# A change to a kernel

A Trainium2 kernel in Tile for eight cores. Each change is traced through the code before it is run; then its result is given, and at the end why.

## The inputs

From the reference program:

~~~python
kernel_name = 'mk_sandwich_d1_jaxref_r4_ea11cb'
~~~

The reference program's inputs, by name, type and shape, before any split over the cores:

~~~text
L0_attn_x: bfloat16 [4, 2048, 256]
L0_attn_weight_qkv: bfloat16 [256, 768]
L0_attn_out_w: bfloat16 [256, 256]
L0_attn_out_b: bfloat16 [256]
L0_ffn_W_r: bfloat16 [256, 256]
L0_ffn_W_k: bfloat16 [256, 256]
L0_ffn_W_v: bfloat16 [256, 256]
L0_ffn_mu_r: bfloat16 [256]
L0_ffn_mu_k: bfloat16 [256]
~~~

## The kernel

This version passes the check below.

~~~python
import numpy as np
import concourse.bass as bass
from concourse import mybir
from concourse.libnrt import PhysicalAddress, get_dma_mask_from_physical, logical_to_physical_core_id
F32 = mybir.dt.float32
BF16 = mybir.dt.bfloat16
I32 = mybir.dt.int32
ACT = mybir.ActivationFunctionType
ALU = mybir.AluOpType
AX = mybir.AxisListType
PE, DVE, POOL, ACTE, SP = (mybir.EngineType.PE, mybir.EngineType.DVE, mybir.EngineType.Pool,
                           mybir.EngineType.Activation, mybir.EngineType.SP)
def input_shard_spec():
    return {"L0_attn_x": (("core_a", "core_b"), "hbm", None)}
def route(arm, target):
    base = arm.logical - arm.logical % 8
    odd = arm.node_id_4 & 1
    src = logical_to_physical_core_id(arm.logical, odd, trn_type="TRN2")
    dst = logical_to_physical_core_id(base + target, odd, trn_type="TRN2")
    return PhysicalAddress.from_phys(dst).pnc, arm.pa.rid, get_dma_mask_from_physical(src, dst)
def engines(mask):
    return bin(mask).count("1")
KEYS = {
    'st16a': 58.9, 'mv16a': 47, 'st10a': 53.2, 'st12a': 61.7, 'st13a': 62.5, 'wT0a': 59, 'wT3a': -99,
    'vo6a': -129.5, 'q0a': -93.8, 'q2a': -130, 'acc1b': 24, 'acc1c': 3, 's24a': 23.5, 'acc2c': -1002.1,
    's29a': 27.5, 's30a': 12.5, 'b0a': -998.8, 'k0a': 22.5, 'k1b': 27, 'k2b': 27, 'r2b': -1004.6, 'v2a': 17.5,
    'y2a': 17.5,
}
class Plan:
    LATENCY = {(PE, PE): 0.0, (DVE, DVE): 0.127, (ACTE, ACTE): 0.153, (POOL, DVE): 0.08, (POOL, POOL): 0.1}
    def __init__(self, slots, free, keys, patience):
        self.keys, self.patience, self.counts = keys, patience, {}
        self.slots = {tag: [None] * n for tag, n in slots.items()}
        self.free = dict(free)
        self.ops, self.writers, self.users, self.tags = [], {}, {}, {}
    def given(self, t, *names):
        for name in names:
            self.writers[name] = [dict(eng=None, end=t)]
    def op(self, eng, dur, key, fn, r=(), w=(), new=None, lag=0.0, other=None):
        o = dict(ways=[(eng, dur, fn)] + ([other] if other else []), key=key, new=new, lag=lag, end=None, n=len(self.ops),
                 deps=[d for name in r for d in self.writers[name]])
        if new:
            self.tags[new[0]] = new[1]
            w = tuple(w) + (new[0],)
        for name in w:
            self.writers.setdefault(name, []).append(o)
        if w:
            name = w[0] if isinstance(w[0], str) else "%s%s" % w[0]
            self.counts[name] = self.counts.get(name, -1) + 1
            o["label"] = name + "abcdefgh"[self.counts[name]]
            o["key"] = self.keys.get(o["label"], key)
        for name in set(r) | set(w):
            if name in self.tags:
                self.users.setdefault(name, []).append(o)
        self.ops.append(o)
    def ready(self, o, eng):
        t = self.free.get(eng, 0.0)
        for d in o["deps"]:
            if d["end"] is None:
                return None
            gap = 0.0 if d["eng"] is None else self.LATENCY.get((d["eng"], eng), 0.2 if d["eng"] == PE else 0.16)
            t = max(t, d["end"] + o["lag"] + gap)
        if o["new"]:
            for d in self.users.get(self.slots[o["new"][1]][0], ()):
                if d["end"] is None:
                    return None
                t = max(t, d["end"] + (0.0 if d["eng"] == eng else 0.16))
        return t
    def emit(self):
        todo, done = self.ops, []
        self.ops = []
        while todo:
            cands = []
            for o in todo:
                ways = [(t + way[1], t, way) for way in o["ways"] for t in (self.ready(o, way[0]),) if t is not None]
                if ways:
                    cands.append(min(ways, key=lambda v: v[:2]) + (o,))
            _, first, way, f = min(cands, key=lambda c: (c[1], c[3]["key"]))
            on_pe, others, margin = self.patience[0]
            limit = first + (on_pe if way[0] == PE else others) * way[1]
            _, start, way, o = min((c for c in cands if c[2][0] == way[0] and
                                    (c[1] <= first or c[1] < limit and c[3]["key"] < f["key"] - margin)),
                                   key=lambda c: (c[3]["key"], c[3]["n"]))
            o["eng"], o["start"], o["end"], o["fn"] = way[0], start, start + way[1], way[2]
            self.free[o["eng"]] = o["end"]
            if o["new"]:
                q = self.slots[o["new"][1]]
                q.pop(0)
                q.append(o["new"][0])
            todo.remove(o)
            done.append(o)
        self.patience = self.patience[1:]
        for o in sorted(done, key=lambda o: o["start"]):
            o["fn"]()
def kernel(tc, ins, outs):
    nc = tc.nc
    x = ins["L0_attn_x"]
    out = outs[0]
    EPS = 1e-5
    ORDER = [4, 5, 6, 7, 0, 1, 2, 3]
    Q_LIMIT = 3.0
    UNIT = 2.0 ** -10
    eps_col = [207.0 / 4096.0]
    eps_col.append(round((256.0 * EPS - eps_col[0] ** 2) ** 0.5 * 2 ** 14) / 2 ** 14)
    with (
        tc.sbuf_pool(name="sb", bufs=1) as sb,
        tc.sbuf_pool(name="wk", bufs=8) as wk,
        tc.sbuf_pool(name="pp", bufs=6) as pp,
        tc.psum_pool(name="ps", bufs=2) as ps,
        tc.psum_pool(name="pm", bufs=4) as pm,
    ):
        xk_o = sb.tile([128, 2, 8, 128], BF16, name="xk_o")
        xk_p = sb.tile([128, 2, 8, 128], BF16, name="xk_p")
        v_o = sb.tile([128, 8, 258], BF16, name="v_o")
        v_p = sb.tile([128, 8, 258], BF16, name="v_p")
        bnd = sb.tile([128, 256], BF16, name="bnd")
        group = {j: 5 if j == 6 else j for j in range(8)}
        recv = {j: sb.tile([128, 8, 2 if j == 5 else 1, 256], BF16, name="recv%d" % j) for j in set(group.values())}
        y_out = {j: sb.tile([128, 2 if j == 5 else 1, 256], BF16, name="y%d" % j) for j in set(group.values())}
        x_sb = sb.tile([128, 8, 256], BF16, name="x_sb")
        wqkv = sb.tile([128, 2, 768], BF16, name="wqkv")
        wo = sb.tile([128, 2, 256], BF16, name="wo")
        wf = sb.tile([128, 3, 2, 256], BF16, name="wf")
        b_t = sb.tile([128, 2, 128], BF16, name="b_t")
        mu_bf = sb.tile([128, 2, 2], BF16, name="mu_bf")
        mu = sb.tile([128, 2, 2], F32, name="mu")
        nu = sb.tile([128, 2, 2], F32, name="nu")
        warm = sb.tile([128, 512], BF16, name="warm")
        ident = sb.tile([128, 128], BF16, name="ident")
        drop = sb.tile([128, 2, 256], BF16, name="drop")
        drop_k = sb.tile([128, 2, 256], BF16, name="drop_k")
        cent = sb.tile([128, 2, 256], BF16, name="cent")
        sign = sb.tile([128, 2], BF16, name="sign")
        mu_bc = sb.tile([128, 2, 2, 128], BF16, name="mu_bc")
        sel = sb.tile([128, 128], BF16, name="sel")
        ones = sb.tile([128, 128], BF16, name="ones")
        mhalf = sb.tile([128, 16], F32, name="mhalf")
        xn = sb.tile([128, 8, 256], BF16, name="xn")
        mv1 = sb.tile([128, 8, 2], F32, name="mv1")
        rs1 = sb.tile([128, 8], F32, name="rs1")
        wT = sb.tile([128, 4, 2, 256], BF16, name="wT")
        G = sb.tile([128, 2, 256], BF16, name="G")
        Wvo = sb.tile([128, 2, 256], BF16, name="Wvo")
        QgT = sb.tile([128, 2, 8, 128], BF16, name="QgT")
        wfT = sb.tile([128, 3, 2, 256], BF16, name="wfT")
        wmix = sb.tile([128, 2, 2, 2, 256], BF16, name="wmix")
        x1 = sb.tile([128, 8, 256], BF16, name="x1")
        xn1T = sb.tile([128, 2, 9, 128], BF16, name="xn1T")
        xr = x[0].rearrange("(p j) c -> p j c", j=8)
        wqkv_d = ins["L0_attn_weight_qkv"].rearrange("(a p) d -> p a d", p=128)
        nc.sync.dma_start(out=x_sb[:, 4:6, :], in_=xr[:, 4:6, :])
        nc.scalar.dma_start(out=wqkv[:, :, 0:512], in_=wqkv_d[:, :, 0:512])
        nc.sync.dma_start(out=x_sb[:, 6:8, :], in_=xr[:, 6:8, :])
        nc.sync.dma_start(out=x_sb[:, 0:4, :], in_=xr[:, 0:4, :])
        nc.scalar.dma_start(out=wqkv[:, :, 512:768], in_=wqkv_d[:, :, 512:768])
        nc.scalar.dma_start(out=wo[:], in_=ins["L0_attn_out_w"].rearrange("(a p) d -> p a d", p=128))
        nc.gpsimd.memset(b_t[:], 0.0)
        nc.gpsimd.memset(mhalf[:], -0.5)
        nc.gpsimd.memset(xn[:, :, 255:256], UNIT)
        nc.gpsimd.memset(v_o[:, :, 256:257], eps_col[0])
        nc.gpsimd.memset(v_o[:, :, 257:258], eps_col[1])
        with nc.allow_non_contiguous_dma(reason="small vectors, one element per partition"):
            nc.sync.dma_start(out=b_t[:, :, 127:128], in_=ins["L0_attn_out_b"].rearrange("(a p o) -> p a o", p=128, o=1))
            nc.sync.dma_start(out=mu_bf[:, 0, :], in_=ins["L0_ffn_mu_r"].rearrange("(a p) -> p a", p=128))
            nc.sync.dma_start(out=mu_bf[:, 1, :], in_=ins["L0_ffn_mu_k"].rearrange("(a p) -> p a", p=128))
        for i, n in enumerate(("L0_ffn_W_r", "L0_ffn_W_k", "L0_ffn_W_v")):
            nc.sync.dma_start(out=wf[:, i], in_=ins[n].rearrange("(a p) d -> p a d", p=128))
        pid = nc.sync.partition_id()
        manual = tc.manual_schedule(engines={PE, DVE, POOL, ACTE, SP})
        manual.__enter__()
        nc.vector.memset(warm[:], 0.0)
        nc.vector.memset(drop[:], 0.0)
        nc.vector.memset(ident[:], 0.0)
        nc.vector.memset(bnd[0:1, :], 0.0)
        nc.vector.memset(cent[:], -1.0 / 256.0)
        nc.vector.memset(ones[:], 1.0)
        nc.vector.memset(sel[:], 0.0)
        def diagonal(ap, n, fill):
            nc.gpsimd.affine_select(out=ap, in_=ap, compare_op=ALU.not_equal, fill=fill, base=0,
                                    pattern=[[-1, n]], channel_multiplier=1)
        diagonal(drop[:, 0, 0:128], 128, 1.0)
        diagonal(drop[:, 1, 128:255], 127, 1.0)
        nc.gpsimd.affine_select(out=drop[:, 1, 0:255], in_=drop[:, 1, 0:255], compare_op=ALU.not_equal, fill=-1.0,
                                base=-127, pattern=[[0, 255]], channel_multiplier=1)
        diagonal(ident[:], 128, 1.0)
        nc.vector.tensor_copy(out=drop_k[:], in_=drop[:])
        nc.vector.memset(drop_k[:, :, 255:256], 1.0 / 16.0)
        def last_row(ap, fill):
            nc.gpsimd.affine_select(out=ap, in_=ap, compare_op=ALU.not_equal, fill=fill, base=-127, pattern=[[0, 1]],
                                    channel_multiplier=1)
        last_row(drop_k[:, 1, 255:256], -255.0 / 16.0)
        nc.gpsimd.memset(sign[:], 1.0)
        last_row(sign[:, 1:2], -1.0 + 2.0 ** -8)
        wps = pm.tile([128, 512], F32, name="warm_ps", tag="m")
        for _ in range(6):
            nc.tensor.matmul(wps[:], lhsT=warm[:, 0:128], rhs=warm[:], start=True, stop=True)
        cc_ctx = tc.collective(replica_groups=[list(range(8))],
                               shared_outs=[xk_p[:], v_p[:], bnd[0:1, :]] + [r[:] for r in recv.values()], sems=12)
        cc = cc_ctx.__enter__()
        s_xk, s_v, s_bnd, *s_out = cc.sems
        def pow_half(dst, var, n):
            nc.gpsimd.tensor_tensor(out=dst, in0=var, in1=mhalf[:, :n], op=ALU.pow)
        plan = Plan({"s": 2, "acc": 2, "m": 4}, {PE: 3.3, DVE: 2.3, ACTE: 3.6, POOL: 3.7},
                    KEYS, [(0.3, 0.0, 0.4), (0.3, 0.0, 5.0)])
        op = plan.op
        T = {}
        for t, names in ((2.38, ("x4", "x5")), (3.32, ("w0", "w1")), (3.65, ("x6", "x7")), (4.1, ("w2",)),
                         (4.86, ("x0", "x1", "x2", "x3")), (5.3, ("w3",)), (5.5, ("b_t",)), (7.0, ("wf",))):
            plan.given(t, *names)
        def psum(name, shape, dtype=F32):
            T[name] = (pm if plan.tags[name] == "m" else ps).tile(shape, dtype, name=name[0] + "_ps", tag=plan.tags[name])
            return T[name]
        def chain(dst, terms, start=True, stop=True):
            for i, (l, r) in enumerate(terms):
                nc.tensor.matmul(dst, lhsT=l, rhs=r, start=(start and i == 0), stop=(stop and i == len(terms) - 1))
        def keys(g, k):
            return (xk_o, v_o, (4, 0)[g] + k) if g < 2 else (xk_p, v_p, (4, 0)[g - 2] + k)
        def scores(i, t, g):
            for k in range(4):
                xk, _, kt = keys(g, k)
                chain(T["s", i][:, k, :], [(xk[:, c, kt, :], QgT[:, c, t, :]) for c in range(2)])
        def qk(i, t, g):
            psum(("s", i), [128, 4, 128])
            scores(i, t, g)
        def evacuate(key, dst, name, scale=1.0, eng=None, w=(), dve_time=0.598):
            def on_act():
                nc.scalar.activation(out=dst, in_=T[name][:], func=ACT.Copy, scale=scale)
            def on_dve():
                nc.vector.tensor_scalar(dst, T[name][:], scale, None, ALU.mult)
            act, dve = (ACTE, 0.478, on_act), (DVE, dve_time, on_dve)
            op(*(dve if eng == DVE else act)[:2], key, (dve if eng == DVE else act)[2], r=[name], w=w,
               other=dve if eng is None else None)
        def stats1(p0, key):
            def bn(p):
                T["st1", p] = wk.tile([128, 6], F32, name="st1")
                nc.vector.bn_stats(out=T["st1", p][:], in_=x_sb[:, p, :])
            def ve():
                T["ve1", p0] = wk.tile([128, 2], F32, name="ve1")
                nc.vector.tensor_scalar(T["ve1", p0][:], mv1[:, p0:p0 + 2, 1], EPS, None, ALU.add)
            for p in (p0, p0 + 1):
                op(DVE, 0.335, key, lambda p=p: bn(p), r=["x%d" % p], w=[("st1", p)])
            for p in (p0, p0 + 1):
                op(DVE, 0.075, key - 30, lambda p=p: nc.vector.bn_aggr(out=mv1[:, p, :], in_=T["st1", p][:]), r=[("st1", p)],
                   w=[("mv1", p0)])
            op(DVE, 0.07, key - 30, ve, r=[("mv1", p0)], w=[("ve1", p0)])
            op(POOL, 0.664, key, lambda: pow_half(rs1[:, p0:p0 + 2], T["ve1", p0][:], 2), r=[("ve1", p0)], w=[("rs1", p0)])
            for p in (p0, p0 + 1):
                op(DVE, 0.256, key, lambda p=p: nc.vector.tensor_scalar(xn[:, p, 0:255], x_sb[:, p, 0:255], mv1[:, p, 0:1],
                                                                        rs1[:, p:p + 1], ALU.subtract, ALU.mult),
                   r=[("rs1", p0)], w=[("xn", p0)])
        def xT(p0, key):
            def transposes():
                pt = psum(("xt", p0), [128, 2, 2, 128], BF16)
                for p in range(2):
                    for c in range(2):
                        nc.tensor.transpose(out=pt[:, c, p, :], in_=xn[:, p0 + p, c * 128:(c + 1) * 128], identity=ident[:])
            op(PE, 0.264, key, transposes, r=[("xn", p0)], new=(("xt", p0), "m"))
            evacuate(key, xk_o[:, :, p0:p0 + 2, :], ("xt", p0), w=[("xk", p0), "xk"], dve_time=0.331)
        def weight_T(i, src, rhs, tag, key, r):
            def mm():
                pt = psum(("wT", i), [128, 2, 256])
                for k in range(2):
                    chain(pt[:, k, :], [(src[:, a, k * 128:(k + 1) * 128], rhs[:, a, :]) for a in range(2)])
            op(PE, (0.85, 0.85, 0.43, 0.43)[i], key, mm, r=r, new=(("wT", i), tag))
            evacuate(key, wT[:, i], ("wT", i), eng=ACTE if i < 2 else None, w=[("w", i)])
        def contract_d(dst, name, i0, i1, scale, bias, key, r=()):
            def mm():
                pt = psum((name, 0), [128, 2, 256])
                for a in range(2):
                    chain(pt[:, a, :], [(wT[:, i0, d, a * 128:(a + 1) * 128], wT[:, i1, d, :]) for d in range(2)],
                          stop=not (bias and a == 1))
                if bias:
                    chain(pt[:, 1, :], [(b_t[:, e, :], cent[:, e, :]) for e in range(2)], start=False)
            op(PE, 0.43 + 0.27 * bias, key, mm, r=[("w", i0), ("w", i1)] + list(r), new=((name, 0), "m"))
            evacuate(key, dst[:], (name, 0), scale, w=[name])
        def qg(p0, key):
            def mm():
                qp = psum(("q", p0), [128, 2, 2, 128])
                for c2 in range(2):
                    chain(qp[:, c2], [(G[:, c1, c2 * 128:(c2 + 1) * 128], xk_o[:, c1, p0:p0 + 2, :]) for c1 in range(2)])
            op(PE, 0.524, key, mm, r=[("xk", p0), "G"], new=(("q", p0), "m"))
            evacuate(key, QgT[:, :, p0:p0 + 2, :], ("q", p0), w=[("Q", p0)])
        def guard(p0, key, eng, e, dur):
            def square():
                T["sq1", p0] = wk.tile([128, 2, 2, 128], BF16, name="q_sq")
                eng.tensor_tensor(out=T["sq1", p0][:], in0=QgT[:, :, p0:p0 + 2, :], in1=QgT[:, :, p0:p0 + 2, :], op=ALU.mult)
            def norm():
                n_ps = psum(("n", 0), [128, 8]) if first else T["n", 0]
                for t in range(2):
                    chain(n_ps[:, p0 + t:p0 + t + 1], [(T["sq1", p0][:, c, t, :], sign[:, c:c + 1]) for c in range(2)])
            first = p0 == 4
            op(e, dur, key, square, r=[("Q", p0)], w=[("sq1", p0)])
            if first:
                op(PE, 0.09, key, norm, r=[("sq1", p0)], new=(("n", 0), "acc"))
            else:
                op(PE, 0.09, key, norm, r=[("sq1", p0), ("n", 0)], w=[("n", 0)])
        def vproj(p0, tag, key, eng=None):
            def mm():
                vp = psum(("vo", p0), [128, 2, 256])
                for p in range(2):
                    chain(vp[:, p, :], [(xk_o[:, c, p0 + p, :], Wvo[:, c, :]) for c in range(2)])
            op(PE, 0.524, key, mm, r=[("xk", p0), "Wvo"], new=(("vo", p0), tag))
            evacuate(key, v_o[:, p0:p0 + 2, 0:256], ("vo", p0), eng=eng, w=["v"])
        def exchange(dst, src, sem):
            for arm in tc.SwitchCoreId([POOL], n=512):
                pnc, rid, mask = route(arm, arm.logical % 8 ^ 1)
                cc.remote_dma(dst, src, remote_sem=sem, pid=pnc, routing_id=rid, dma_engine_mask=mask)
                cc.wait_inc(sem, engines(mask), acquire=[dst])
        def wf_T(i):
            def mm():
                pt = psum(("wf", i), [128, 2, 256], BF16)
                for a in range(2):
                    for k in range(2):
                        nc.tensor.transpose(out=pt[:, k, a * 128:(a + 1) * 128], in_=wf[:, i, a, k * 128:(k + 1) * 128],
                                            identity=ident[:])
            op(PE, 0.264, 1.5 + i, mm, r=["wf"], new=(("wf", i), "m"))
            evacuate(1.5 + i, wfT[:, i], ("wf", i), w=["wfT%d" % i], dve_time=0.331)
        def centre():
            for a in range(2):
                diagonal(cent[:, a, a * 128:(a + 1) * 128], 128, 255.0 / 256.0)
        def scale_bias():
            nc.gpsimd.tensor_scalar(b_t[:, :, 127], b_t[:, :, 127], 1.0 / UNIT, 0.0, ALU.mult, ALU.add)
        def worst():
            T["n_max"] = sb.tile([128, 1], F32, name="n_max")
            nc.vector.tensor_reduce(out=T["n_max"][:], in_=T["n", 0][:], axis=AX.X, op=ALU.max)
        def compare():
            T["over"] = sb.tile([128, 1], BF16, name="over")
            nc.vector.tensor_scalar(T["over"][:], T["n_max"][:], Q_LIMIT, None, ALU.is_gt)
        def count():
            chain(psum(("o", 0), [128, 1])[0:1, :], [(T["over"][:], ones[:, 0:1])])
        flag = sb.tile([1, 1], I32, name="flag")
        op(POOL, 0.48, -98, centre, w=["cent"])
        op(POOL, 0.16, -90, scale_bias, r=["b_t"], w=["b_t"])
        for i, p0 in enumerate((4, 6, 0, 2)):
            stats1(p0, -100 + i)
            xT(p0, -50 + i)
        weight_T(0, wqkv[:, :, 0:256], drop, "s", -60, ["w0"])
        weight_T(1, wqkv[:, :, 256:512], drop_k, "s", -60, ["w1"])
        contract_d(G, "G", 0, 1, 1.0 / 16.0, False, -55)
        weight_T(2, wqkv[:, :, 512:768], drop, "acc", 45, ["w2"])
        weight_T(3, wo, cent, "acc", 46, ["w3", "cent"])
        contract_d(Wvo, "Wvo", 2, 3, 1.0, True, 47, r=["b_t"])
        for i, p0 in enumerate((4, 6, 0, 2)):
            qg(p0, -45 + i)
            guard(p0, i, nc.vector, DVE, 0.335)
            vproj(p0, "m", 60 + i)
        op(POOL, 0.4, -50, lambda: exchange(xk_p[:], xk_o[:], s_xk), r=["xk"])
        op(POOL, 0.4, 9, lambda: exchange(v_p[:], v_o[:], s_v), r=["v"])
        op(DVE, 0.075, -40, worst, r=[("n", 0)], w=["n_max"])
        op(DVE, 0.07, -40, compare, r=["n_max"], w=["over"])
        op(PE, 0.05, -40, count, r=["over"], new=(("o", 0), "acc"))
        op(DVE, 0.065, -40, lambda: nc.vector.tensor_copy(out=flag[:], in_=T["o", 0][0:1, :]), r=[("o", 0)], w=["flag"])
        for i in range(2):
            op(PE, 0.53, 70 + i, lambda i=i: qk(i, 4, i), r=["xk", ("Q", 4)], new=(("s", i), "s"))
        plan.emit()
        taken = max(plan.writers["flag"][-1]["end"] + 0.82, plan.free[PE] + 0.3)
        plan.free.update({e: max(plan.free[e], taken + (0.15 if e == ACTE else 0.0)) for e in (PE, DVE, ACTE)})
        unsafe = nc.values_load(flag[0:1, 0:1], engines=[PE, DVE], min_val=0, max_val=128,
                                skip_runtime_bounds_check_because="a count of at most 128 partitions")
        with tc.If(unsafe > 0):
            for t in range(8):
                mx = wk.tile([128, 4], F32, name="mx")
                for g in range(4):
                    s_ps = ps.tile([128, 4, 128], F32, name="f_ps", tag="acc")
                    xk = (xk_o, xk_p)[g // 2]
                    for c in range(2):
                        nc.tensor.matmul(s_ps[:], lhsT=QgT[:, c, t, :], rhs=xk[:, c, 4 * (g % 2):4 * (g % 2) + 4, :],
                                         start=(c == 0), stop=(c == 1))
                    nc.vector.tensor_reduce(out=mx[:, g:g + 1], in_=s_ps[:], axis=AX.XY, op=ALU.max)
                m1 = wk.tile([128, 1], F32, name="m1")
                nc.vector.tensor_reduce(out=m1[:], in_=mx[:], axis=AX.X, op=ALU.max)
                nc.vector.tensor_scalar(sel[:, 127:128], m1[:], -1.0 / UNIT, None, ALU.mult)
                m_ps = ps.tile([128, 128], F32, name="m_ps", tag="acc")
                nc.tensor.matmul(m_ps[:], lhsT=sel[:], rhs=ident[:], start=True, stop=True)
                nc.vector.tensor_tensor(out=QgT[:, 1, t, :], in0=QgT[:, 1, t, :], in1=m_ps[:], op=ALU.add)
            for i in range(2):
                scores(i, 4, i)
        of = out.rearrange("b s c -> (b s) c").rearrange("(r p j) c -> p r j c", r=8, p=128, j=8)
        LAST, FOLDED, LATE = -1000.0, (1, 2), 80.0
        def small(name):
            T[name] = wk.tile([128, 1], F32, name=name[0])
            return T[name]
        def work(name, shape):
            T[name] = wk.tile(shape, BF16, name=name[0])
            return T[name]
        def attention(i, t, g):
            def exp():
                T["p", i] = pp.tile([128, 4, 128], BF16, name="pT")
                nc.scalar.activation(out=T["p", i][:], in_=T["s", i][:], func=ACT.Exp)
            def pv():
                acc = psum(("acc", t), [128, 512]) if g == 0 else T["acc", t]
                for k in range(4):
                    _, v, kt = keys(g, k)
                    nc.tensor.matmul(acc[:, 0:258], lhsT=T["p", i][:, k, :], rhs=v[:, kt, 0:258],
                                     start=(g == 0 and k == 0), stop=(g == 3 and k == 3))
            if i > 1:
                op(PE, 0.53, i - 2.1, lambda: qk(i, t, g), new=(("s", i), "s"))
            op(ACTE, 0.478, i, exp, r=[("s", i)], w=[("p", i)])
            if g == 0:
                op(PE, 0.53, i, pv, r=[("p", i)], new=(("acc", t), "acc"))
            else:
                op(PE, 0.53, i, pv, r=[("p", i), ("acc", t)], w=[("acc", t)])
        def exchange_boundary():
            xn1 = T["xn1", 7]
            for arm in tc.SwitchCoreId([POOL], n=512):
                rank = arm.logical % 8
                if rank % 2 == 0:
                    pnc, rid, mask = route(arm, rank ^ 1)
                    cc.remote_dma(bnd[0:1, :], xn1[127:128, :], remote_sem=s_bnd, pid=pnc, routing_id=rid,
                                  dma_engine_mask=1)
                else:
                    cc.wait_inc(s_bnd, 1, acquire=[bnd[0:1, :]])
        def send(j0, n, sems, key):
            parts = 128 // len(sems)
            pieces = [(sem, slice(i * parts, (i + 1) * parts)) for i, sem in enumerate(sems)]
            def transfer():
                for arm in tc.SwitchCoreId([POOL], n=512):
                    rank = arm.logical % 8
                    if rank:
                        pnc, rid, mask = route(arm, 0)
                        for sem, p in pieces:
                            cc.remote_dma(recv[j0][p, rank], y_out[j0][p], remote_sem=sem, pid=pnc,
                                          routing_id=rid, dma_engine_mask=mask)
                    else:
                        base = arm.logical - rank
                        odd = arm.node_id_4 & 1
                        ph = [logical_to_physical_core_id(base + r, odd, trn_type="TRN2") for r in range(8)]
                        total = sum(engines(get_dma_mask_from_physical(ph[r], ph[0])) for r in range(1, 8))
                        for sem, p in pieces:
                            cc.wait_inc(sem, total, acquire=[recv[j0][p]])
            def own():
                queue.dma_start(out=of[:, 0, j0:j0 + n, :], in_=y_out[j0][:])
            def others(p):
                nc.sync.dma_start(out=of[p, 1:8, j0:j0 + n, :], in_=recv[j0][p, 1:8], cond=(pid == 0))
            ys = [("y", j) for j in range(j0, j0 + n)]
            op(POOL, 0.4, key, transfer, r=ys, w=[("sent", j0)])
            queue = nc.scalar if j0 in (2, 3, 4) else nc.sync
            op(ACTE if j0 in (2, 3, 4) else SP, 0.1 if j0 in (2, 3, 4) else 0.4, LATE if j0 in (2, 3, 4) else 0, own, r=ys)
            for _, p in pieces:
                op(SP, 0.4, 0, lambda p=p: others(p), r=[("sent", j0)], w=[("stored", j0)], lag=2.6)
        def post(t, e):
            last = t == 3
            k = LAST if last else e
            def acc():
                return T["acc", t][:, 0:256]
            op(ACTE, 0.357, k, lambda: nc.scalar.activation(out=work(("sq", t), [128, 258])[:], in_=T["acc", t][:, 0:258],
                                                            func=ACT.Square, scale=1.0 / 16.0, accum_out=small(("v2", t))[:]),
               r=[("acc", t)], w=[("v2", t)])
            op(POOL, 0.505, k, lambda: pow_half(small(("rs", t))[:], T["v2", t][:], 1), r=[("v2", t)], w=[("rs", t)])
            if last:
                def covariance():
                    nc.vector.scalar_tensor_tensor(out=work(("xu", t), [128, 256])[:], in0=T["xc", t][:], scalar=1.0,
                                                   in1=acc(), op0=ALU.mult, op1=ALU.mult, accum_out=small(("c2", t))[:])
                op(DVE, 0.256, 3, lambda: nc.vector.tensor_scalar(work(("xc", t), [128, 256])[:], x_sb[:, t, :], mv1[:, t, 0:1],
                                                                  2.0 / 256.0, ALU.subtract, ALU.mult), w=[("xc", t)])
                op(DVE, 0.07, 3, lambda: nc.vector.tensor_scalar(small(("vx", t))[:], mv1[:, t, 1:2], 1.0 + EPS, None, ALU.add),
                   w=[("vx", t)])
                op(DVE, 0.335, k, covariance, r=[("v2", t), ("acc", t), ("xc", t)], w=[("c2", t)])
                op(DVE, 0.13, k + 1, lambda: nc.vector.tensor_scalar(small(("el", t))[:], T["acc", t][:, 256:257],
                                                                 T["acc", t][:, 256:257], -EPS / eps_col[0] ** 2, ALU.mult,
                                                                 ALU.mult), r=[("v2", t), ("acc", t)], w=[("el", t)])
                op(DVE, 0.13, k, lambda: nc.vector.scalar_tensor_tensor(out=small(("q", t))[:], in0=T["rs", t][:],
                                                                        scalar=T["el", t][:], in1=T["c2", t][:],
                                                                        op0=ALU.mult, op1=ALU.add),
                   r=[("rs", t), ("el", t), ("c2", t)], w=[("q", t)])
                op(DVE, 0.13, k, lambda: nc.vector.scalar_tensor_tensor(out=small(("ve", t))[:], in0=T["q", t][:],
                                                                        scalar=T["rs", t][:], in1=T["vx", t][:],
                                                                        op0=ALU.mult, op1=ALU.add),
                   r=[("rs", t), ("q", t), ("vx", t)], w=[("ve", t)])
            op(DVE, 0.396, k + 40 * last, lambda: nc.vector.scalar_tensor_tensor(out=x1[:, t, :], in0=acc(), scalar=T["rs", t][:],
                                                                     in1=x_sb[:, t, :], op0=ALU.mult, op1=ALU.add),
               r=[("acc", t), ("rs", t)], w=[("x1", t)])
            if not last:
                statistics("a", t, k, lambda: x1[:, t, :], ("x1", t), EPS)
            op(POOL, 0.505, k, lambda: pow_half(small(("rs3", t))[:], T["ve", t][:], 1), r=[("ve", t)], w=[("rs3", t)])
            op(DVE, 0.256, k, lambda: nc.vector.tensor_scalar(work(("xn1", t), [128, 256])[:], x1[:, t, :],
                                                              mv1[:, t, 0:1] if last else T["mva", t][:, 0:1],
                                                              T["rs3", t][:], ALU.subtract, ALU.mult),
               r=[("x1", t), ("rs3", t)], w=[("xn1", t)])
            if t == 7:
                op(POOL, 0.4, k, exchange_boundary, r=[("xn1", t)], w=["bnd"])
            def transposes():
                pt = psum(("xT", t), [128, 2, 128], BF16)
                for c in range(2):
                    nc.tensor.transpose(out=pt[:, c, :], in_=T["xn1", t][:, c * 128:(c + 1) * 128], identity=ident[:])
            op(PE, 0.132, k, transposes, r=[("xn1", t)], new=(("xT", t), "m"))
            op(ACTE, 0.264, k, lambda: nc.scalar.copy(out=xn1T[:, :, t + 1, :], in_=T["xT", t][:]),
               r=[("xT", t)], w=[("xn1T", t + 1)],
               other=(DVE, 0.2, lambda: nc.vector.tensor_copy(out=xn1T[:, :, t + 1, :], in_=T["xT", t][:])) if t < 4 else None)
            if t == 7:
                op(ACTE, 0.264, k + 2, lambda: nc.scalar.copy(out=xn1T[:, :, 0, 1:128], in_=T["xT", t][:, :, 0:127]),
                   r=[("xT", t)], w=[("xn1T", 0)])
        def statistics(tag, t, k, src, name, eps):
            def aggr():
                T["mv" + tag, t] = wk.tile([128, 2], F32, name="mv" + tag)
                nc.vector.bn_aggr(out=T["mv" + tag, t][:], in_=T["st" + tag, t][:])
            def stats():
                T["st" + tag, t] = wk.tile([128, 6], F32, name="st" + tag)
                nc.vector.bn_stats(out=T["st" + tag, t][:], in_=src())
            ve = "ve" if tag == "a" else "vf"
            op(DVE, 0.335, k, stats, r=[name], w=[("st" + tag, t)])
            op(DVE, 0.075, min(k, LAST + 1) if t < 5 else k, aggr, r=[("st" + tag, t)], w=[("mv" + tag, t)])
            op(DVE, 0.07, min(k, LAST + 1) if t < 5 else k, lambda: nc.vector.tensor_scalar(small((ve, t))[:], T["mv" + tag, t][:, 1:2], eps, None, ALU.add),
               r=[("mv" + tag, t)], w=[(ve, t)])
        def boundary_column():
            def column():
                bp = psum(("b", 0), [128, 2])
                for c in range(2):
                    nc.tensor.matmul(bp[:, c:c + 1], lhsT=bnd[0:1, c * 128:(c + 1) * 128], rhs=ones[0:1, 0:1],
                                     start=True, stop=True)
            op(PE, 0.13, 25, column, r=["bnd"], new=(("b", 0), "m"), lag=4.0)
            op(ACTE, 0.06, 25, lambda: nc.scalar.copy(out=xn1T[:, :, 0, 0:1], in_=T["b", 0][:].unsqueeze(2)),
               r=[("b", 0)], w=[("xn1T", 0)])
        def gate(t, k):
            last = t in (3, 4)
            def v():
                vp = psum(("v", t), [128, 256])
                chain(vp[:], [(T["ka", t][:, c, :], wfT[:, 2, c, :]) for c in range(2)])
            op(PE, 0.263, k, v, r=[("ka", t), "wfT2"], new=(("v", t), "m"))
            op(DVE, 0.335, k, lambda: nc.vector.scalar_tensor_tensor(out=work(("z", t), [128, 256])[:], in0=T["th", t][:],
                                                                     scalar=1.0, in1=T["v", t][:], op0=ALU.add, op1=ALU.mult),
               r=[("th", t), ("v", t)], w=[("z", t)])
            statistics("f", t, k, lambda: T["z", t][:], ("z", t), 4 * EPS)
            op(POOL, 0.505, k, lambda: pow_half(small(("rs4", t))[:], T["vf", t][:], 1), r=[("vf", t)], w=[("rs4", t)])
            if last:
                op(DVE, 0.196, k + 10, lambda: nc.vector.tensor_scalar(work(("zc", t), [128, 256])[:], T["z", t][:],
                                                                       T["mvf", t][:, 0:1], None, ALU.subtract),
                   r=[("z", t), ("mvf", t)], w=[("zc", t)])
                op(DVE, 0.396, k, lambda: nc.vector.scalar_tensor_tensor(out=y_out[group[t]][:, t - group[t], :], in0=T["zc", t][:],
                                                                         scalar=T["rs4", t][:], in1=x1[:, t, :],
                                                                         op0=ALU.mult, op1=ALU.add),
                   r=[("zc", t), ("rs4", t), ("x1", t)], w=[("y", t)])
                return
            if t < 3:
                k = LAST + (45, 2, 3)[t]
            def normalized(eng):
                return lambda: eng.tensor_scalar(work(("yn", t), [128, 256])[:], T["z", t][:], T["mvf", t][:, 0:1],
                                                 T["rs4", t][:], ALU.subtract, ALU.mult)
            op(DVE, 0.256, k, normalized(nc.vector), r=[("z", t), ("rs4", t)], w=[("yn", t)])
            def residual(eng):
                return lambda: eng.tensor_tensor(out=y_out[group[t]][:, t - group[t], :], in0=T["yn", t][:], in1=x1[:, t, :], op=ALU.add)
            if t < 3:
                op(DVE, 0.202, k, residual(nc.vector), r=[("yn", t), ("x1", t)], w=[("y", t)],
                   other=(POOL, 0.623, residual(nc.gpsimd)))
            else:
                op(POOL, 0.623, k, residual(nc.gpsimd), r=[("yn", t), ("x1", t)], w=[("y", t)])
        def relu_square(t, k):
            def relu(eng):
                dst, src = work(("kr", t), [128, 2, 128]), T["k", t]
                if eng == DVE:
                    nc.vector.tensor_scalar(dst[:], src[:], 0.0, None, ALU.max)
                else:
                    nc.scalar.activation(out=dst[:], in_=src[:], func=ACT.Relu)
            def square(eng):
                dst, src = work(("ka", t), [128, 2, 128]), T["kr", t]
                if eng == DVE:
                    nc.vector.tensor_tensor(out=dst[:], in0=src[:], in1=src[:], op=ALU.mult)
                else:
                    nc.scalar.activation(out=dst[:], in_=src[:], func=ACT.Square)
            either = t in (1, 2, 3, 4)
            op(ACTE, 0.264, k, lambda: relu(ACTE), r=[("k", t)], w=[("kr", t)],
               other=(DVE, 0.331, lambda: relu(DVE)) if either else None)
            op(ACTE, 0.307, k, lambda: square(ACTE), r=[("kr", t)], w=[("ka", t)],
               other=(DVE, 0.202, lambda: square(DVE)) if either else None)
        def tanh(t, k, src=None):
            op(ACTE, 0.264, k, lambda: nc.scalar.activation(out=work(("th", t), [128, 256])[:], in_=T["r", t][:], func=ACT.Tanh,
                                                            scale=0.5), r=[src or ("r", t)], w=[("th", t)])
        def ffn(t, k):
            xp, xc = xn1T[:, :, t, :], xn1T[:, :, t + 1, :]
            xs = [("xn1T", t), ("xn1T", t + 1)]
            def both(ap):
                return ap.unsqueeze(1).to_broadcast([128, 2, 2, 128])
            if t in FOLDED:
                def kmm(w):
                    kp = psum(("k", t), [128, 2, 128]) if w else T["k", t]
                    for e in range(2):
                        chain(kp[:, e, :], [(wmix[:, 1, w, c, e * 128:(e + 1) * 128], (xc, xp)[w][:, c, :]) for c in range(2)],
                              start=(w == 1 and e == 0), stop=(w == 0 and e == 1))
                def rmm(w):
                    rp = psum(("r", t), [128, 256]) if w else T["r", t]
                    chain(rp[:], [((xc, xp)[w][:, c, :], wmix[:, 0, w, c, :]) for c in range(2)], start=w == 1, stop=w == 0)
                op(PE, 0.263, k - 2, lambda: kmm(1), r=[xs[0], "wmix1"], new=(("k", t), "m"))
                op(PE, 0.263, k - 2, lambda: rmm(1), r=[xs[0], "wmix0"], new=(("r", t), "m"))
                op(PE, 0.263, k, lambda: kmm(0), r=[xs[1], ("k", t)], w=[("k", t)])
                op(PE, 0.263, k, lambda: rmm(0), r=[xs[1], ("r", t)], w=[("r", t)])
            else:
                op(DVE, 0.202, k, lambda: nc.vector.tensor_tensor(out=work(("d", t), [128, 2, 128])[:], in0=xc, in1=xp,
                                                                  op=ALU.subtract), r=xs, w=[("d", t)])
                op(DVE, 0.335, k, lambda: nc.vector.tensor_tensor(out=work(("part", t), [128, 2, 2, 128])[:],
                                                                  in0=both(T["d", t][:]), in1=mu_bc[:], op=ALU.mult),
                   r=[("d", t), "mu_bc"], w=[("part", t)])
                op(DVE, 0.335, k, lambda: nc.vector.tensor_tensor(out=work(("mix", t), [128, 2, 2, 128])[:],
                                                                  in0=T["part", t][:], in1=both(xp), op=ALU.add),
                   r=[("part", t)] + xs, w=[("mix", t)])
                def kmm():
                    kp = psum(("k", t), [128, 2, 128])
                    for e in range(2):
                        chain(kp[:, e, :], [(wfT[:, 1, c, e * 128:(e + 1) * 128], T["mix", t][:, 1, c, :]) for c in range(2)])
                def rmm():
                    chain(psum(("r", t), [128, 256])[:], [(T["mix", t][:, 0, c, :], wfT[:, 0, c, :]) for c in range(2)])
                op(PE, 0.263, k, kmm, r=[("mix", t), "wfT1"], new=(("k", t), "m"))
                op(PE, 0.263, k, rmm, r=[("mix", t), "wfT0"], new=(("r", t), "m"))
            relu_square(t, k)
            tanh(t, k)
            gate(t, k)
        def last_ffn():
            xs = {j: xn1T[:, :, j + 1, :] for j in (2, 3, 4)}
            early = {3: (2, 1), 4: (4, 0)}
            late = {3: (3, 0), 4: (3, 1)}
            def k_part(t, half, first):
                kp = psum(("k", t), [128, 2, 128]) if first else T["k", t]
                j, w = half[t]
                for e in range(2):
                    chain(kp[:, e, :], [(wmix[:, 1, w, c, e * 128:(e + 1) * 128], xs[j][:, c, :]) for c in range(2)],
                          start=(first and e == 0), stop=(not first and e == 1))
            def r_part(t, half, first):
                if first and t == 4:
                    psum(("r", 43), [128, 2, 256])
                T["r", t] = rp = T["r", 43][:, 4 - t, :]
                j, w = half[t]
                chain(rp, [(xs[j][:, c, :], wmix[:, 0, w, c, :]) for c in range(2)],
                      start=(first and t == 4), stop=(not first and t == 3))
            for t, k in ((4, 35), (3, 37)):
                op(PE, 0.263, k, lambda t=t: k_part(t, early, True), r=[("xn1T", early[t][0] + 1), "wmix1"], new=(("k", t), "s"))
            op(PE, 0.263, 37, lambda: r_part(4, early, True), r=[("xn1T", 5), "wmix0"], new=(("r", 43), "acc"))
            op(PE, 0.263, 37, lambda: r_part(3, early, True), r=[("xn1T", 3), ("r", 43)], w=[("r", 43)])
            for t in (4, 3):
                op(PE, 0.263, LAST, lambda t=t: k_part(t, late, False), r=[("xn1T", 4), ("k", t)], w=[("k", t)])
            for t in (4, 3):
                op(PE, 0.263, LAST + 1, lambda t=t: r_part(t, late, False), r=[("xn1T", 4), ("r", 43)], w=[("r", 43)])
            relu_square(4, LAST)
            relu_square(3, LAST)
            for t in (4, 3):
                tanh(t, LAST + 1, ("r", 43))
            gate(4, LAST)
            gate(3, LAST + 1)
        def prepare_ffn():
            for i in range(3):
                wf_T(i)
            op(POOL, 0.1, 0, lambda: nc.gpsimd.tensor_copy(out=mu[:], in_=mu_bf[:]), w=["mu"])
            op(POOL, 0.1, 0, lambda: nc.gpsimd.tensor_scalar(nu[:], mu[:], -1.0, 1.0, ALU.mult, ALU.add), r=["mu"], w=["nu"])
            op(POOL, 0.6, 0, lambda: nc.gpsimd.tensor_copy(out=mu_bc[:], in_=mu_bf[:].unsqueeze(3).to_broadcast([128, 2, 2, 128])),
               w=["mu_bc"])
            for m in range(2):
                for w, f in ((0, mu), (1, nu)):
                    for c in range(2):
                        op(POOL, 0.5, 3 + 4 * c, lambda m=m, w=w, f=f, c=c: nc.gpsimd.tensor_scalar(
                            wmix[:, m, w, c, :], wfT[:, m, c, :], f[:, m, c:c + 1], 0.0, ALU.mult, ALU.add),
                           r=["mu", "nu", "wfT%d" % m], w=["wmix%d" % m])
        steps = [(4, 0), (4, 1), (5, 0), (5, 1), (4, 2), (4, 3), (5, 2), (5, 3)]
        steps += [(t, g) for t in ORDER[2:] for g in range(4)]
        prepare_ffn()
        for i, (t, g) in enumerate(steps):
            attention(i, t, g)
        end = {t: steps.index((t, 3)) for t in ORDER}
        for t in ORDER:
            post(t, end[t])
            if t == 7:
                boundary_column()
        sends = {6: (5, 2), 7: (7, 1), 0: (0, 1), 1: (1, 1), 2: (2, 1)}
        for i, t in enumerate((5, 6, 7, 0, 1, 2)):
            k = end[t] + 2 if t > 4 else {0: 26, 1: 34, 2: 36}[t]
            ffn(t, k)
            if t in sends:
                send(*sends[t], s_out[i - 1:i], k)
        last_ffn()
        send(4, 1, s_out[5:7], LAST + 2)
        send(3, 1, s_out[7:9], LAST + 2)
        plan.emit()
        manual.__exit__(None, None, None)
        cc_ctx.__exit__(None, None, None)
~~~

## The check

Each version is built for the chip and then run in the instruction-level simulator with its race detector on. The run must end, and the outputs must be finite and agree with the reference within bounds. A version can fail by a data race, a semaphore race, a deadlock, NaN or inf, wrong values, a read of memory that it has not written, or a refusal by the build. The simulator fills memory that was never written with NaN and refuses most reads of bytes that still belong to an earlier tile. Tile gives a tile its slot at its first write; tiles of one tag take their slots in the order in which the code first writes them, while other ready work may be reordered; a deadlock over slots is found when the kernel is built. The race detector takes semaphore waits and drains, with what follows from them, as order. Queue order serves between TensorE's matmuls and transposes, except in the row-tile case below; on another engine it does not order a compute instruction's write after an earlier compute instruction's read, whatever the distance. It also counts as data races, when nothing orders them, two engines on one PSUM bank and 32-partition quadrant, reads included; two matmuls from different row tiles of one tiling mode into one bank and quadrant; and two Pool instructions in which different Q7 cores both read or both write the same 16 partitions, the cores being counted from each operand's start partition. A wait on an engine's compute instruction covers its earlier compute instructions. Most reads of SBUF or PSUM bytes last written under another tensor's name are refused, padding included.

## Change 1, to the kernel above

~~~diff
--- before.py
+++ after.py
@@ -195,9 +195,9 @@
         for _ in range(6):
             nc.tensor.matmul(wps[:], lhsT=warm[:, 0:128], rhs=warm[:], start=True, stop=True)
         cc_ctx = tc.collective(replica_groups=[list(range(8))],
-                               shared_outs=[xk_p[:], v_p[:], bnd[0:1, :]] + [r[:] for r in recv.values()], sems=12)
+                               shared_outs=[xk_p[:], v_p[:], bnd[0:1, :]] + [r[:] for r in recv.values()], sems=13)
         cc = cc_ctx.__enter__()
-        s_xk, s_v, s_bnd, *s_out = cc.sems
+        s_xk, s_v, s_bnd, s_done, *s_out = cc.sems
         def pow_half(dst, var, n):
             nc.gpsimd.tensor_tensor(out=dst, in0=var, in1=mhalf[:, :n], op=ALU.pow)
         plan = Plan({"s": 2, "acc": 2, "m": 4}, {PE: 3.3, DVE: 2.3, ACTE: 3.6, POOL: 3.7},
@@ -410,6 +410,7 @@
                                   dma_engine_mask=1)
                 else:
                     cc.wait_inc(s_bnd, 1, acquire=[bnd[0:1, :]])
+        issued = {}
         def send(j0, n, sems, key):
             parts = 128 // len(sems)
             pieces = [(sem, slice(i * parts, (i + 1) * parts)) for i, sem in enumerate(sems)]
@@ -420,7 +421,11 @@
                         pnc, rid, mask = route(arm, 0)
                         for sem, p in pieces:
                             cc.remote_dma(recv[j0][p, rank], y_out[j0][p], remote_sem=sem, pid=pnc,
-                                          routing_id=rid, dma_engine_mask=mask)
+                                          routing_id=rid, dma_engine_mask=mask, local_sem=s_done)
+                        issued[rank] = issued.get(rank, 0) + len(pieces) * engines(mask)
+                        if j0 == 3:
+                            cc.wait_inc(s_done, issued[rank], acquire_for_writing=[y[:] for y in y_out.values()],
+                                        block_collective=True)
                     else:
                         base = arm.logical - rank
                         odd = arm.node_id_4 & 1
~~~

### Trace

1. The hunks, in order.
   - `sems=12` becomes 13. The unpack gains `s_done` as the fourth name, before `*s_out`.
   - A Python dict `issued = {}` is created once, outside `send`.
   - In `transfer`, for rank not 0, `local_sem=s_done` is added to each remote DMA out of `y_out[j0][p]`. `issued[rank]` grows by `len(pieces) * engines(mask)`. For `j0 == 3`, `cc.wait_inc(s_done, issued[rank], acquire_for_writing=..., block_collective=True)` follows.
   - No tile, PSUM bank, pool tag or operand shape changes.

2. Does the unpack shift a semaphore? Before, 12 - 3 left 9 in `s_out`; now 13 - 4 also leaves 9. The uses are `s_out[i - 1:i]` for i = 1..5, giving indices 0 to 4, then `s_out[5:7]` and `s_out[7:9]`. All nine exist and every send keeps its own. The count closes.

3. Increments that one core posts on `s_done`. Let m be `engines(mask)` for its rank. The sends have j0 = 5, 7, 0, 1, 2 with one piece each, and 4 and 3 with two pieces each, so 5 + 2 + 2 = 9 pieces. The remote side already counts `engines(...)` per piece in `total`. If the local side posts the same, one core ends at 9m. The Trainium skill's DMA page says each participating engine posts a +1 after its data, which fits a count by engines. The printed lines do not define `local_sem` beyond that.

4. Is `j0 == 3` the last transfer, so that the sum is complete when it is used? `fn()` runs in order of planned start. `gate(3, LAST + 1)` comes after `gate(4, LAST)`, and y3 waits for the long post(3) chain and then `late` halves. The key `'y2a': 17.5` lowers y2's rank, but `others` patience is 0.0, so work that can start earlier goes first. Transfer 3 last is the likely order; the times are not worked out in full here. A later transfer would make the awaited sum smaller.

5. How often does the accumulation line run? It sits inside `for arm in tc.SwitchCoreId([POOL], n=512)`, whose body is Python run while each arm is built. `arm.logical % 8` and `base = arm.logical - rank` give meaning to logical ids of 8 and above, and `arm.pa.rid` comes per arm. With 512 arms, 64 of them have the same rank. The key of `issued` is `rank`, not `arm.logical`, and nothing resets it between arms.

6. Trips by hand for rank 1, on the reading of 512 arms and one m.
   - First send, j0 = 5: the first arm of this rank sets `issued[1]` to m, the second to 2m, and the 64th to 64m.
   - After the five single-piece sends: 5 * 64m = 320m.
   - After j0 = 4 with two pieces: 320m + 128m = 448m.
   - j0 = 3: the first arm of this rank adds 2m and emits a wait for 450m. The 33rd of this rank emits 514m. The last, the 64th, emits 576m.
   - At run time a core takes one arm per switch and posts only 9m.

7. Can anything fill the gap? `s_done` is named only as `local_sem` of these DMAs. `exchange` and `exchange_boundary` pass no local semaphore, and peers raise `remote_sem`, which is `s_xk`, `s_v`, `s_bnd` or from `s_out`. Thus 9m stays below even 450m. The wait on ranks 1 to 7 could never be met. Were the switch to yield only eight arms, `issued[rank]` would be 9m and the wait would be met; the iterator itself is not printed.

8. Remaining places. Could different increments meet the wait on `s_done`? With the true total, all pieces are needed, so no partial set would do. `acquire_for_writing` lists `y_out` tiles, written by y ops on DVE or Pool before their sends; no new byte is read. Rank 0's arm holds neither a DMA with `local_sem=s_done` nor a `wait_inc` on `s_done`. The local store `own` still reads `y_out`, and two reads do not conflict.

9. Weighing. Semaphore numbering, the piece count and operands close. The fault met first is the build-time total keyed by rank across arms of many chips: the wait asks for at least 450m where 9m arrive, on every schedule. The residual doubt is how many arms the switch really yields. The forecast is a hang of the Pool queue on ranks 1 to 7.

Verdict before the run: it deadlocks (chance of passing: 27 in 100).

### Result

The version deadlocked.

~~~text
concourse.bass_interp.DeadlockException: Deadlock detected!
 Core 2 deadlocked waiting for Sem97 (barrier_Pool_Activation_PE_DVE_SP_release), sem=0 is_ge 1 in instruction I-20584
 Core 2 deadlocked waiting for Sem97 (barrier_Pool_Activation_PE_DVE_SP_release), sem=0 is_ge 1 in instruction I-20586
~~~

## Trying a fix

Step 6 found it: `issued[rank]` adds up over arms of equal rank. Core 2 (rank 2) shows only the consequence, Sem97 at 0 where 1 is asked, likely because Pool is held at `s_done`. The total must be kept per arm, by `arm.logical`, across the seven sends.

~~~diff
--- before.py
+++ after.py
@@ -423,7 +423,7 @@
                             cc.remote_dma(recv[j0][p, rank], y_out[j0][p], remote_sem=sem, pid=pnc,
                                           routing_id=rid, dma_engine_mask=mask, local_sem=s_done)
-                        issued[rank] = issued.get(rank, 0) + len(pieces) * engines(mask)
+                        issued[arm.logical] = issued.get(arm.logical, 0) + len(pieces) * engines(mask)
                         if j0 == 3:
-                            cc.wait_inc(s_done, issued[rank], acquire_for_writing=[y[:] for y in y_out.values()],
+                            cc.wait_inc(s_done, issued[arm.logical], acquire_for_writing=[y[:] for y in y_out.values()],
                                         block_collective=True)
                     else:
~~~

Each arm now sums its own nine pieces, so ranks 1 to 7 wait for 9m and post 9m. All increments are counted before the wait passes, and rank 0's arm has neither a send nor a wait on `s_done`. The risk left is that the local side posts a count other than `engines(mask)`, or that transfer 3 is not emitted last; both look less likely than the sum closing. Chance of passing: 80 in 100.

The patched version deadlocked.

~~~text
concourse.bass_interp.DeadlockException: Deadlock detected!
 Core 1 deadlocked waiting for Sem97 (barrier_Pool_Activation_PE_DVE_SP_release), sem=0 is_ge 1 in instruction I-20539
 Core 1 deadlocked waiting for Sem97 (barrier_Pool_Activation_PE_DVE_SP_release), sem=0 is_ge 1 in instruction I-20541
~~~

### A second try, on top of the first

The run shows Core 1 likewise at Sem97, 0 where 1 is asked, so the first patch fell short or its cause was incomplete. The barrier line names no missing count; likely Pool still stands at `s_done`. A key by `arm.logical` adds once per arm only if no two arms share that value. `logical_to_physical_core_id(arm.logical, odd, ...)` takes the node's parity from `arm.node_id_4` apart from `arm.logical`, so with `n=512` logical ids may well repeat per node. Four visits per id would make a later arm ask up to 36m, and the first still 6 * 7m + 3m - 9m too many by the order of visits, against 9m posted. The repair counts pieces once per `transfer`, outside the arm loop: 5 + 2 + 2 = 9, then multiplies by the arm's own `engines(mask)`.

~~~diff
--- before.py
+++ after.py
@@ -416,4 +416,5 @@
             pieces = [(sem, slice(i * parts, (i + 1) * parts)) for i, sem in enumerate(sems)]
             def transfer():
+                issued[0] = issued.get(0, 0) + len(pieces)
                 for arm in tc.SwitchCoreId([POOL], n=512):
                     rank = arm.logical % 8
@@ -423,7 +424,6 @@
                             cc.remote_dma(recv[j0][p, rank], y_out[j0][p], remote_sem=sem, pid=pnc,
                                           routing_id=rid, dma_engine_mask=mask, local_sem=s_done)
-                        issued[arm.logical] = issued.get(arm.logical, 0) + len(pieces) * engines(mask)
                         if j0 == 3:
-                            cc.wait_inc(s_done, issued[arm.logical], acquire_for_writing=[y[:] for y in y_out.values()],
+                            cc.wait_inc(s_done, issued[0] * engines(mask), acquire_for_writing=[y[:] for y in y_out.values()],
                                         block_collective=True)
                     else:
~~~

The total no longer depends on how many arms the switch yields or how their ids repeat: every arm of rank 1 to 7 asks for nine pieces times its own mask. If the local side posts one per masked engine, the wait is met. The open risk is that it posts fewer, which neither run has separated from a repeated key; that weighs heavily against the repair. Chance of passing: 57 in 100.

The patched version passed the check.

The pass confirms that the count is cured: the blocking wait is met once pieces are counted outside the arm loop, and no wait or overlap is given up. No message names `s_done`, but the last diff alters only the count asked there, so that count was too large under `arm.logical` as well. Why ids repeat over the visits stays a guess, since the iterator is not printed. "Each arm now sums its own nine pieces", in the first try, is therefore false. "6 * 7m + 3m - 9m too many" is false: with four visits the first arm asks for 28m + 2m = 30m, 21m too many. The patched version was not run on a chip.

## Why change 1 failed

A total gathered in Python over exclusive arms does not in general match what one core posts, unless its key differs for every visit that one switch makes and stays the same for one core from send to send. The rule comes from the code and the two runs: `arm.logical` did not separate the visits. Before the change nothing was carried from arm to arm, since `total` is computed afresh in each. `cc.wait_inc` normally executes nothing; `block_collective=True` makes it a Pool wait. A chip would hang too: the Trainium skill's page on debugging hangs lists unsatisfiable semaphore waits as a cause.

The trace in hindsight. Steps 5 and 6 decided it, with the total that spans arms a core does not take. Step 6 took 64 arms per rank and one m for all; no run shows 450m or 576m. Step 7 left the number of arms open, and the pass rules out its case of an `issued[rank]` equal to 9m. Step 5 contrasted `rank` with `arm.logical`, but the first try showed that this key is not enough. Step 3's guess for `local_sem` is supported by the pass as far as at least the awaited count arrives. As to step 4's order, the patched version counts the pieces sent so far, so its blocking wait would be met with a later send too.

To carry over. When a wait's total is accumulated in Python inside the arms of a core switch, check whether its key separates every visit that only different cores take, or count outside the arm loop, and compare the total with what one core posts along its own arms.
